# A change to a kernel

A Trainium2 kernel in raw Bass. Each change is traced through the code before it is run; then its result is given, and at the end why.

## The inputs

From the reference program:

~~~python
kernel_name = 'mk_macaron_d4_jaxref_r8_d0d5e8'
~~~

The reference program's inputs, by name, type and shape:

~~~text
L0_attn_src: float32 [16, 256, 128]
L0_attn_Wq: float32 [128, 128]
L0_attn_bq: float32 [128]
L0_attn_Wk: float32 [128, 128]
L0_attn_bk: float32 [128]
L0_attn_Wv: float32 [128, 128]
L0_attn_bv: float32 [128]
L0_attn_Wo: float32 [128, 128]
L0_attn_bo: float32 [128]
L0_ffn_wg: float32 [64, 128]
L0_ffn_shared_w1: float32 [768, 128]
L0_ffn_shared_w2: float32 [128, 384]
L0_ffn_expert_w1: float32 [64, 768, 128]
L0_ffn_expert_w2: float32 [64, 128, 384]
L1_attn_in_W: float32 [128, 128]
L1_attn_in_b: float32 [128]
L1_attn_log_dt: float32 [128]
L1_attn_C: float32 [128, 32, 2]
L1_attn_log_A_real: float32 [128, 32]
L1_attn_A_imag: float32 [128, 32]
L1_attn_D_skip: float32 [128]
L1_attn_glu_W: float32 [256, 128]
L1_attn_glu_b: float32 [256]
L1_attn_out_W: float32 [128, 128]
L1_attn_out_b: float32 [128]
L1_ffn_U1: float32 [128, 32]
L1_ffn_V1: float32 [32, 512]
L1_ffn_b1: float32 [512]
L1_ffn_U2: float32 [512, 32]
L1_ffn_V2: float32 [32, 128]
L1_ffn_b2: float32 [128]
L2_attn_Wq: float32 [128, 128]
L2_attn_Wk: float32 [128, 128]
L2_attn_Wv: float32 [128, 128]
L2_attn_Wo: float32 [128, 128]
L2_attn_global_token_indices: int32 [16]
L2_ffn_W1: float32 [512, 128]
L2_ffn_b1: float32 [512]
L2_ffn_W2: float32 [128, 512]
L2_ffn_b2: float32 [128]
L3_attn_ln_w: float32 [128]
L3_attn_ln_b: float32 [128]
L3_attn_in_proj_w: float32 [512, 128]
L3_attn_conv_w: float32 [256, 1, 4]
L3_attn_conv_b: float32 [256]
L3_attn_x_proj_w: float32 [40, 256]
L3_attn_dt_proj_w: float32 [256, 8]
L3_attn_dt_proj_b: float32 [256]
L3_attn_A_log: float32 [256, 16]
L3_attn_D: float32 [256]
L3_attn_out_proj_w: float32 [128, 256]
L3_ffn_qw: float32 [128, 128]
L3_ffn_qb: float32 [128]
L3_ffn_kw: float32 [128, 32]
L3_ffn_kb: float32 [32]
L3_ffn_vw: float32 [128, 32]
L3_ffn_vb: float32 [32]
L3_ffn_ow: float32 [128, 128]
L3_ffn_ob: float32 [128]
L3_ffn_gate_w: float32 [128, 8]
L3_ffn_w1: float32 [8, 128, 256]
L3_ffn_w2: float32 [8, 256, 128]
L3_ffn_norm1_w: float32 [128]
L3_ffn_norm2_w: float32 [128]
~~~

## The kernel

This version passes the check below. Parts that the changes do not touch are left out, as marked.

~~~python
from contextlib import ExitStack
import concourse.bass as bass
from concourse import mybir
F32 = mybir.dt.float32
BF16 = mybir.dt.bfloat16
U32 = mybir.dt.uint32
I32 = mybir.dt.int32
ALU = mybir.AluOpType
ACT = mybir.ActivationFunctionType
AX_X = mybir.AxisListType.X
P = 128
D = 128
TOKENS = 4096
SEQ = 256
TILES = TOKENS // P
TPG = 4
GROUPS = TILES // TPG
GT = TPG * P
# ... lines 19 to 23 left out
SLOTS = 10240
TABLES = 2
FAR = 65536.0
class Phase:
    left = []
    def __init__(self, nc, name):
        self.nc, self.name, self.ctx, self.sems = nc, name, ExitStack(), []
# ... lines 31 to 36 left out
    def sb(self, name, shape, dt=F32):
        return self.ctx.enter_context(self.nc.sbuf_tensor(f"{self.name}_{name}", shape, dt))
    def bank(self, name, dt=F32):
        return self.ctx.enter_context(self.nc.psum_tensor(f"{self.name}_{name}", [P, 512], dt))
    def sem(self, name):
        self.sems.append(self.nc.alloc_semaphore(f"{self.name}_{name}"))
        return self.sems[-1]
# ... lines 44 to 48 left out
def ahead(eng, n, unroll, front, body):
    front(0, 0, 0)
    def steps(i, last):
        for u in range(unroll):
            if u + 1 < unroll:
                front(i, u + 1, unroll * i + u + 1)
            elif not last:
                front(i + 1, 0, unroll * i + unroll)
            body(i, u, unroll * i + u)
    steps(0, False)
    if n // unroll > 2:
        with eng.Fori(1, n // unroll - 1) as i:
            steps(i, False)
    steps(n // unroll - 1, True)
def stream(eng, n, unroll, step):
    def steps(i, last):
        for u in range(unroll):
            def at(d, u=u):
                if u + d < unroll:
                    return i, u + d, unroll * i + u + d
                return None if last else (i + 1, u + d - unroll, unroll * i + u + d)
            step(at)
# ... lines 71 to 83 left out
def hold(eng, mark, sem, value):
    eng.wait_ge(sem, value)
    eng.sem_inc(mark, 1)
def first(k):
    return isinstance(k, int) and k == 0
class Rsqrt:
    def __init__(self, ph, c, name, n):
        self.nc, self.mark = ph.nc, c.mark_g
        self.v, self.y, self.t = (ph.sb(f"{name}_{s}", [P, n]) for s in "vyt")
        self.seeding, self.seeded, self.newton, self.solved = (
            ph.sem(f"{name}_{s}") for s in ("seeding", "seeded", "newton", "solved"))
    def dve(self, v, src, k, scale, eps):
        nc = self.nc
        nc.vector.tensor_scalar(self.v[:, :], src, scale, eps, ALU.mult, ALU.add).then_inc(self.seeding, 1)
# ... lines 98 to 101 left out
        nc.vector.tensor_scalar(self.y[:, :].bitcast(I32), self.t[:, :].bitcast(I32), -1.0, float(0x5F3759DF),
                                ALU.mult, ALU.add).then_inc(self.seeded, 1)
    def pool(self, g, k):
        nc, v, y, t = self.nc, self.v[:, :], self.y[:, :], self.t[:, :]
        g.wait_ge(self.seeded, k + 1)
        for i in range(3):
            n = 11 * k + 4 * i
            if i:
                g.wait_ge(self.newton, n)
            nc.gpsimd.tensor_tensor(t, y, y, ALU.mult).then_inc(self.newton, 1)
            g.wait_ge(self.newton, n + 1)
            nc.gpsimd.tensor_tensor(t, t, v, ALU.mult).then_inc(self.newton, 1)
            hold(g, self.mark, self.newton, n + 2)
# ... lines 115 to 120 stand in the diff
            k = unroll * i + u
# ... lines 122 to 135 stand in the diff
        self.xn = rows if rows is not None else [ph.sb(f"xn{i}", [P, TPG, D]) for i in range(2)]
        self.xnT = [ph.sb(f"xnT{i}", [P, GT]) for i in range(2)]
        self.bank = bank if bank is not None else ph.bank("front")
        if norm:
            self.st = ph.sb("st", [P, self.n, 6])
            self.mv = ph.sb("mv", [P, self.n, 2])
            if at_once:
                self.parts = [Rsqrt(ph, c, "ln0", TPG), Rsqrt(ph, c, "ln1", TILES - TPG)]
            else:
                self.rsqrt = Rsqrt(ph, c, "ln", self.n)
        self.stats = ph.sem("stats")
        self.moments = ph.sem("moments")
        self.rows_ready = ph.sem("rows_ready")
        self.turned = ph.sem("turned")
        self.xnT_ready = ph.sem("xnT_ready")
# ... lines 151 to 161 left out
    def dve_part(self, v, part):
        a, b = ((0, TPG), (TPG, TILES))[part]
        for t in range(a, b):
            self.nc.vector.bn_stats(self.st[:, t, :], self.x[:, t, :]).then_inc(self.stats, 1)
        v.wait_ge(self.stats, b)
        for t in range(a, b):
            self.nc.vector.bn_aggr(self.mv[:, t, :], self.st[:, t, :]).then_inc(self.moments, 1)
        v.wait_ge(self.moments, b)
        self.parts[part].dve(v, self.mv[:, a:b, 1], 0, 1.0, LN_EPS)
    def dve_stats(self, v, k):
        nc = self.nc
        n = self.n
        for t in range(n):
            nc.vector.bn_stats(self.st[:, t:t + 1, :], self.x[:, bass.ds(n * k + t, 1), :]).then_inc(self.stats, 1)
# ... lines 176 to 180 left out
    def dve_rows(self, v, k, p, free=None):
# ... lines 182 to 184 left out
        if not self.at_once:
            v.wait_ge(self.rsqrt.solved, k + 1)
        elif first(k):
            v.wait_ge(self.parts[0].solved, 1)
        else:
            v.wait_ge(self.parts[1].solved, 1)
        if free:
            free()
        for t in range(TPG):
            if not self.at_once:
                s, rs = slice(t, t + 1), self.rsqrt.y[:, t:t + 1]
            else:
                s = bass.ds(TPG * k + t, 1)
                rs = self.parts[0].y[:, t:t + 1] if first(k) else self.parts[1].y[:, bass.ds(TPG * (k - 1) + t, 1)]
# ... lines 199 to 212 stand in the diff
            self.rsqrt.pool(g, k)
    def pe(self, pe, k, p):
        pe.wait_ge(self.rows_ready, TPG * (k + 1))
        if not first(k):
            pe.wait_ge(self.xnT_ready, k)
        for t in range(TPG):
            m = self.nc.tensor.transpose(self.bank[:, t * P:(t + 1) * P], self.xn[p][:, t, 0:D], self.perm[:, :])
        m.then_inc(self.turned, 1)
    def act(self, a, k, p):
        a.wait_ge(self.turned, k + 1)
        if self.scale is None:
            self.nc.scalar.activation(self.xnT[p][:, :], self.bank[:, :], ACT.Copy).then_inc(self.xnT_ready, 1)
        else:
            self.nc.scalar.activation(self.xnT[p][:, :], self.bank[:, :], ACT.Identity, bias=self.bias,
                                      scale=self.scale).then_inc(self.xnT_ready, 1)
class Consts:
    pass
def setup(nc, c, w):
    with Phase(nc, "setup") as ph:
# ... lines 232 to 243 left out
        def _(g):
# ... lines 245 to 257 left out
            nc.gpsimd.iota(di[:, :], pattern=[[1, CHUNK]], base=TOKENS, channel_multiplier=0).then_inc(made, 1)
        @block.vector
        def _(v):
            for E in (64, 8):
                nc.vector.memset(c.blank[E][:, :, :], 0.0).then_inc(blank_made, 1)
# ... lines 263 to 281 left out
def lowrank_ffn(nc, c, name, w):
    with Phase(nc, name) as ph:
        R = 32
# ... lines 285 to 290 left out
        fr = Front(ph, c, c.x, at_once=True)
        pb, qb, ob = ph.bank("p"), ph.bank("q"), ph.bank("o")
        hb = [ph.bank(f"h{i}") for i in range(4)]
        (weights, half, biased, p_done, pT_ready, h_done, gelu_done, q_done, qT_ready, o_done, o_free) = (
            ph.sem(s) for s in ("weights", "half", "biased", "p_done", "pT_ready", "h_done", "gelu_done", "q_done",
# ... lines 296 to 337 left out
        def _(a):
            a.wait_ge(weights, 96)
            def gelu(k):
                a.wait_ge(h_done, k + 1)
                if k >= 2:
                    a.wait_ge(q_done, k - 1)
                for f in range(4):
                    nc.scalar.activation(hT[k % 2][:, f, :], hb[f][:, :], ACT.Gelu_apprx_tanh,
                                         bias=b1[:, f:f + 1]).then_inc(gelu_done, 1)
            def copy_p(k):
                a.wait_ge(p_done, k + 1)
                if k >= 2:
                    a.wait_ge(h_done, k - 1)
# ... lines 351 to 359 left out
        def _(pe):
# ... lines 361 to 369 left out
            def hidden(k):
# ... lines 371 to 376 left out
                m.then_inc(h_done, 1)
# ... lines 378 to 404 left out
def ternary_ffn(nc, c, name, w):
    with Phase(nc, name) as ph:
        w1, w2 = ph.sb("w1", [P, 512]), ph.sb("w2", [P, 4, D])
        b1, b2 = ph.sb("b1", [P, 4]), ph.sb("b2", [P, D])
        tmp, part = ph.sb("tmp", [P, 512]), ph.sb("part", [P, 2])
        scale = ph.sb("scale", [P, 2])
        hT = [ph.sb(f"hT{i}", [P, 4, GT]) for i in range(2)]
        fr = Front(ph, c, c.x, at_once=True)
        ob = ph.bank("o")
        hb = [ph.bank(f"h{i}") for i in range(4)]
        weights, half, biased, tern, sums, h_done, gelu_done, o_done, o_free = (
            ph.sem(s) for s in ("weights", "half", "biased", "tern", "sums", "h_done", "gelu_done", "o_done", "o_free"))
# ... lines 417 to 472 left out
        def _(a):
            def gelu(k, p, fs):
                for f in fs:
                    a.wait_ge(h_done, 4 * k + f + 1)
                    nc.scalar.activation(hT[p][:, f, :], hb[f][:, :], ACT.Gelu,
                                         bias=b1[:, f:f + 1]).then_inc(gelu_done, 1)
            def group(at):
                if at(1):
                    gelu(at(1)[2], at(1)[1], (0, 1))
                if at(2):
                    fr.act(a, at(2)[2], at(2)[1])
                if at(1):
                    gelu(at(1)[2], at(1)[1], (2, 3))
# ... lines 486 to 491 left out
        def _(pe):
# ... lines 493 to 495 left out
            def hidden(k, p, fs):
                pe.wait_ge(fr.xnT_ready, k + 1)
                for f in fs:
                    if not first(k):
                        pe.wait_ge(gelu_done, 4 * k - 3 + f)
                    nc.tensor.matmul(hb[f][:, :], w1[:, f * P:(f + 1) * P], fr.xnT[p][:, :], start=True,
                                     stop=True).then_inc(h_done, 1)
# ... lines 503 to 514 left out
            def group(at):
                i, u, k = at(0)
                if at(1):
                    hidden(at(1)[2], at(1)[1], (0, 1))
                output(k, u, (0, 1))
                if at(2):
                    fr.pe(pe, at(2)[2], at(2)[1])
                if at(1):
                    hidden(at(1)[2], at(1)[1], (2, 3))
                output(k, u, (2, 3))
# ... lines 525 to 528 left out
class FullAttention:
    NB, SUBS, LEAD, NX = 16, 8, 14, 7
    DK = 8
    def __init__(self, ph, c, wq, wk, wv, wo, bq=None, bk=None, bv=None, bo=None, addend=None, kept=None):
        def ring(name, n, shape, dt=F32):
            return [ph.sb(f"{name}{i}", shape, dt) for i in range(n)]
        self.nc, self.c, self.ph = ph.nc, c, ph
# ... lines 536 to 551 left out
        self.on, self.oT = ph.sb("on", [P, T]), ph.sb("oT", [P, T])
# ... lines 553 to 556 left out
        (self.made, self.stats, self.moments, self.shift_ready, self.rows, self.xb_ready, self.turned, self.xnT_ready, self.qk_done,
         self.qkT_ready, self.qk_in, self.v_done, self.v_ready) = (
            ph.sem(s) for s in ("made", "stats", "moments", "shift_ready", "rows", "xb_ready", "turned", "xnT_ready", "qk_done",
# ... lines 560 to 566 left out
    def steps(self):
        for b in range(-4, self.NB + 1):
            for u in range(self.SUBS):
                yield b, u
# ... lines 571 to 586 left out
    def pool_residual(self, g, n):
        if n >= self.NX:
            g.wait_ge(self.finished, n - self.NX + 1)
        g.wait_ge(self.rows, 2 * (n + 1))
# ... lines 591 to 653 left out
    def dve_shift(self, v, n):
        a, b = ((0, 2), (2, TILES))[n]
        v.wait_ge(self.ln[n].solved, 1)
# ... lines 657 to 659 left out
    def dve_rows(self, v, n):
        part = min(n, 1)
        v.wait_ge(self.ln[part].solved, 1)
# ... lines 663 to 707 left out
    def dve_divide(self, v, n):
        v.wait_ge(self.t_done, n + 1)
        rows = self.pb[:, :].rearrange("p (a c) -> p a c", c=32)
# ... lines 711 to 743 left out
    def act_normal(self, a, n):
        part = min(n, 1)
# ... lines 746 to 748 left out
        for t in range(2):
            at = 2 * n + t - 2 * part
            self.nc.scalar.activation(self.xn[n % 2][:, t, :], self.c.x[:, 2 * n + t, :], ACT.Identity,
                                      bias=self.shift[:, 2 * n + t:2 * n + t + 1],
                                      scale=self.ln[part].y[:, at:at + 1]).then_inc(self.rows, 1)
# ... lines 754 to 796 left out
    def act(self, a, more=None):
        for b, u in self.steps():
            if self.real(b):
                for k in range(2):
                    if not self.on_vector(2 * (8 * b + u) + k):
                        self.act_probs(a, 2 * (8 * b + u) + k)
            if u == 0 and self.real(b + 3):
                self.act_rows(a, b + 3)
            if u == 1 and self.real(b + 4) and self.kept is not None:
                self.act_normal(a, b + 4)
            if u == self.LAG - 2 and self.real(b - 1):
                self.act_sums(a, b - 1)
            if u == 2 and self.real(b + 3):
                self.act_queries_keys(a, b + 3)
            if u == 3 and self.real(b + 1):
                self.act_maxima(a, b + 1)
            if u == 6 and self.real(b - 1):
                self.act_back(a, b - 1)
            late = 16 * b + 2 * u - 1
            if 0 <= late < 16 * self.NB and self.on_vector(late):
                self.act_late_probs(a, late)
            if more:
                more(b, u)
# ... lines 820 to 875 left out
    def pe_scores(self, pe, sp, q, k):
# ... lines 877 to 882 left out
        rows = slice(32 * i, 32 * i + 32)
# ... lines 884 to 888 left out
    def pe_probs(self, pe, e, q, k):
# ... lines 890 to 898 left out
        rows = slice(32 * i, 32 * i + 32)
# ... lines 900 to 952 left out
class StateKernel:
# ... lines 954 to 959 left out
    def __init__(self, ph, w, kz):
        self.nc, self.w, self.kz = ph.nc, w, kz
        N, M = self.N, self.M
        self.ldt, self.cc, self.lar, self.ai, self.dsk = (ph.sb(n, s) for n, s in (
            ("ldt", [P, 1]), ("cc", [P, 2, N]), ("lar", [P, N]), ("ai", [P, N]), ("dsk", [P, 1])))
        self.mi, self.mf = ph.sb("mi", [P, M], I32), ph.sb("mf", [P, M])
        self.dt, self.ar = ph.sb("dt", [P, 1]), ph.sb("ar", [P, N])
        self.dr, self.di = ph.sb("dr", [P, N]), ph.sb("di", [P, N])
        self.argr, self.argi, self.turns, self.mag, self.sn, self.cs = (
            ph.sb(n, [P, N, M]) for n in ("argr", "argi", "turns", "mag", "sn", "cs"))
        self.nr, self.ni, self.tr, self.ti, self.den, self.t0, self.cr, self.ci = (
            ph.sb(n, [P, N]) for n in ("nr", "ni", "tr", "ti", "den", "t0", "cr", "ci"))
        self.pr, self.pi, self.pt = (ph.sb(n, [P, N, 16]) for n in ("pr", "pi", "pt"))
        self.big, self.big2 = ph.sb("big", [P, N, 256]), ph.sb("big2", [P, 4, 256])
        self.kk = ph.sb("kk", [P, W_KZ])
        self.loaded, self.placed, self.step, self.to_act, self.from_act, self.stored = (
            ph.sem(f"kz_{s}") for s in ("loaded", "placed", "step", "to_act", "from_act", "stored"))
# ... lines 977 to 1000 left out
    def steps(self, v):
# ... lines 1002 to 1030 left out
        for part in (self.C1, self.C2, self.C3):
# ... lines 1032 to 1101 left out
class BlockAttention:
    NB, DK, B = 16, 16, 64
    QK_IN, MX_IN, RING = 80, 16, 5
    def __init__(self, ph, c, wq, wk, wv, wo, bq, bk, bv, bo):
# ... lines 1106 to 1120 left out
        self.on, self.oT = ph.sb("on", [P, T]), ph.sb("oT", [P, T])
# ... lines 1122 to 1124 left out
        (self.made, self.stats, self.moments, self.rows, self.xb_ready, self.turned, self.xnT_ready, self.qk_done,
         self.qkT_ready, self.v_done, self.v_ready) = (
            ph.sem(s) for s in ("made", "stats", "moments", "rows", "xb_ready", "turned", "xnT_ready", "qk_done",
# ... lines 1128 to 1150 left out
    def pool_residual(self, g, n):
        g.wait_ge(self.rows, 2 * (n + 1))
# ... lines 1153 to 1190 left out
    def dve_rows(self, v, n):
        part = min(n, 1)
        v.wait_ge(self.ln[part].solved, 1)
        if n >= 2:
            v.wait_ge(self.turned, n - 1)
        for t in range(2):
            at = 2 * n + t - 2 * part
            self.nc.vector.tensor_scalar(self.xn[n % 2][:, t, :], self.c.x[:, 2 * n + t, :],
                                         self.mv[:, 2 * n + t, 0:1], self.ln[part].y[:, at:at + 1], ALU.subtract,
                                         ALU.mult).then_inc(self.rows, 1)
    def dve_maxima(self, v, n):
# ... lines 1202 to 1204 left out
        for i in range(4):
            self.nc.vector.tensor_reduce(self.mx[n % 2][:, :, 2 * i:2 * i + 2],
                                         self.strip[i][:, 0:2 * P].rearrange("p (t s k) -> p t s k", t=2, s=2),
                                         AX_X, ALU.max).then_inc(self.mx_ready, 1)
    def dve_divide(self, v, n):
        v.wait_ge(self.t_done, n + 1)
        rows = self.pb[:, :].rearrange("p (a c) -> p a c", c=32)
        self.nc.vector.reciprocal(self.rz[:, :], rows[:, :, 16]).then_inc(self.rz_ready, 1)
# ... lines 1213 to 1257 left out
    def act_queries_keys(self, a, n):
# ... lines 1259 to 1261 left out
        for x, (bias, s) in enumerate(((self.bq, self.DK ** -0.5), (self.bk, 1.0))):
            self.nc.scalar.activation(self.qkT[n % 2][:, x, :], self.fb[:, 2 * P * x:2 * P * x + 2 * P], ACT.Identity,
                                      bias=bias[:, 0:1], scale=s).then_inc(self.qkT_ready, 1)
# ... lines 1265 to 1290 left out
    def act(self, a, side):
        for b in range(-5, self.NB + 1):
            side(b)
            if self.real(b + 4):
                self.act_queries_keys(a, b + 4)
            if self.real(b):
                self.act_probs(a, b)
            if self.real(b - 1):
                self.act_back(a, b - 1)
            if self.real(b + 2):
                self.act_maxima(a, b + 2)
            if self.real(b + 5):
                self.act_rows(a, b + 5)
            if self.real(b):
                self.act_sums(a, b)
# ... lines 1306 to 1310 left out
    def pe_rows(self, pe, n):
        pe.wait_ge(self.rows, 2 * (n + 1))
# ... lines 1313 to 1317 left out
    def pe_strips(self, n, which):
        B = self.B
# ... lines 1320 to 1378 left out
    def pe_weigh(self, pe, n):
        B = self.B
# ... lines 1381 to 1384 left out
        for t in range(2):
            for s in range(2):
                for i in range(4):
                    for k in range(2):
                        rows, at = slice(B * k, B * k + B), (2 * t + s) * B
# ... lines 1390 to 1400 left out
    def pe(self, pe):
        for b in range(-5, self.NB + 1):
            if self.real(b + 2):
                self.pe_scores(pe, b + 2)
            if self.real(b + 4):
                self.pe_queries_keys(pe, b + 4)
            if self.real(b - 1):
                self.pe_turn(pe, b - 1)
            if self.real(b):
                self.pe_probs(pe, b)
            if self.real(b + 4):
                self.pe_values(pe, b + 4)
            if self.real(b - 1):
                self.pe_back(pe, b - 1)
            if self.real(b + 5):
                self.pe_rows(pe, b + 5)
            if self.real(b + 2):
                self.pe_maxima(pe, b + 2)
            if self.real(b):
                self.pe_weigh(pe, b)
            if self.real(b - 1):
                self.pe_out(pe, b - 1)
def block_attention(nc, c, name, w):
    with Phase(nc, name) as ph:
# ... lines 1425 to 1427 left out
        at = BlockAttention(ph, c, wq, wk, wv, wo, bqs, bk, bv[:, :, :].rearrange("p t d -> p (t d)"), bo)
# ... lines 1429 to 1448 left out
        def _(v):
            v.wait_ge(weights, 144)
            nc.vector.tensor_scalar(bqs[:, :], bq[:, :], at.DK ** -0.5, None, ALU.mult).then_inc(ready, 1)
            steps = sk.steps(v)
# ... lines 1453 to 1481 left out
        at = FullAttention(ph, c, wq, wk, wv, wo, addend=addend, kept=kept)
# ... lines 1483 to 1535 left out
class Mixture:
    def __init__(self, nc, ctx, name, E):
        self.E, self.R = E, D + E + 1
        self.rows = nc.dram_tensor(f"{name}_rows", (SLOTS, self.R), F32, kind="Internal").ap()
        self.tables = [nc.dram_tensor(f"{name}_table{i}", (TOKENS + DUMPS * SUB, D), F32, kind="Internal").ap()
                       for i in range(TABLES)]
        self.rows_cleared, self.tables_cleared = (
            ctx.enter_context(nc.semaphore(f"{name}_{n}_cleared")) for n in ("rows", "tables"))
    ROWS_CLEARED = 16 * (SLOTS // (P * CHUNK))
    TABLES_CLEARED = 16 * 2 * TABLES
def clear(c, sp, name):
# ... lines 1547 to 1551 left out
    for n in range(SLOTS // (P * CHUNK)):
        sp.dma_start(blocks[n], c.blank[m.E][:, :, :]).then_inc(m.rows_cleared, 16)
# ... lines 1554 to 1558 left out
class Shared:
    F = 3
    def __init__(self, ph, c, w1, w2):
        self.nc, self.c, self.w1, self.w2 = ph.nc, c, w1, w2
        self.hb = [[ph.bank(f"h{j}{i}") for i in range(2)] for j in range(2)]
        self.ob = ph.bank("o")
        self.sT, self.gT = ph.sb("sT", [P, 2, GT]), ph.sb("gT", [P, self.F, GT])
        self.h_done, self.silu_ready, self.gT_ready, self.o_done, self.o_free = (
            ph.sem(s) for s in ("h_done", "silu_ready", "gT_ready", "o_done", "o_free"))
    def pe_hidden(self, pe, k, xT, f):
        n = self.F * k + f
        pe.wait_ge(self.gT_ready, n + 1 if f > 1 else n + 1)
        for j in range(2):
            m = self.nc.tensor.matmul(self.hb[j][f % 2][:, :], self.w1[:, (self.F * j + f) * P:(self.F * j + f + 1) * P],
                                      xT[:, :], start=True, stop=True)
        m.then_inc(self.h_done, 1)
    def pe(self, pe, k, xT):
        for f in range(self.F):
            self.pe_hidden(pe, k, xT, f)
        pe.wait_ge(self.gT_ready, self.F * (k + 1) + 2)
        pe.wait_ge(self.o_free, k + 1)
        for t in range(TPG):
            for f in range(self.F):
# ... lines 1582 to 1594 stand in the diff
    def dve_gate(self, v, k, f):
        v.wait_ge(self.silu_ready, self.F * k + f + 1)
        self.nc.vector.tensor_tensor(self.gT[:, f, :], self.hb[0][f % 2][:, :], self.sT[:, n_par(k, f), :],
                                     ALU.mult).then_inc(self.gT_ready, 1)
    def dve_add(self, v, k):
        v.wait_ge(self.o_done, k + 1)
        xt = tiles4(self.c.x, k)
        self.nc.vector.scalar_tensor_tensor(out=xt, in0=self.ob[:, :].rearrange("p (t d) -> p t d", t=TPG), scalar=0.5,
                                            in1=xt, op0=ALU.mult, op1=ALU.add).then_inc(self.o_free, 1)
def n_par(k, f):
    return f % 2
def route(nc, c, name, w, source, m, gate, E, K, CAP, kind, shared=None):
    with Phase(nc, name) as ph:
        R = D + E + 1
        wg = ph.sb("wg", [P, E])
        DEPTH = 4
        row = [ph.sb(f"row{i}", [P, TPG, R]) for i in range(DEPTH)]
        rows = m.rows
        idx = [ph.sb(f"idx{i}", [P, TPG, K], U32) for i in range(DEPTH)]
        first_slot = ph.sb("first_slot", [P, E])
        lg, gates, slot, over = (ph.sb(s, [P, TPG, E]) for s in ("lg", "gates", "slot", "over"))
        top, topi, topf = ph.sb("top", [P, TPG, 8]), ph.sb("topi", [P, TPG, 8], U32), ph.sb("topf", [P, TPG * K])
        slotf, mx, total = ph.sb("slotf", [P, TPG * K]), ph.sb("mx", [P, TPG]), ph.sb("total", [P, TPG])
        hot, pick = ph.sb("hot", [P, TPG * K, E]), ph.sb("pick", [P, TPG * K, E])
        mask, cum = ph.sb("mask", [P, TPG, E], BF16), [ph.sb(f"cum{i}", [P, E], BF16) for i in range(2)]
        part = ph.sb("part", [P, E], BF16)
# ... lines 1621 to 1635 stand in the diff
        def _(sp):
            for dst, src in loads:
                sp.dma_start(dst[:], w[src]).then_inc(weights, 16)
            clear(c, sp, name[:-1])
            if name == "l0f1r":
                clear(c, sp, "l0f2")
            sp.wait_ge(weights, 16 * len(loads))
        @block.gpsimd
        def _(g):
# ... lines 1645 to 1664 stand in the diff
            nc.vector.memset(cum[0][:, :], 0.0).then_inc(consts, 1)
            fr.dve_start(v)
            if shared:
                sh.dve_init(v)
            STEPS = 19 if kind == "softmax" else 16
            def front(i, u, k):
# ... lines 1671 to 1678 stand in the diff
                    done[0] += 1 if len(ins) == 1 else 0
                    if wait:
                        v.wait_ge(steps, STEPS * k + done[0])
                v.wait_ge(l_done, k + 1)
                l3 = lb[:, 0:TPG * E].rearrange("p (t e) -> p t e", t=TPG)
                def spread(a):
                    return a.unsqueeze(2).to_broadcast([P, TPG, E])
                if kind == "softmax":
                    link(nc.vector.tensor_reduce(mx[:, :], l3, AX_X, ALU.max))
# ... lines 1688 to 1703 left out
                link(nc.vector.tensor_copy(topf[:, :].rearrange("p (t j) -> p t j", t=TPG), topi[:, :, 0:K]))
                link(nc.vector.tensor_tensor(hot[:, :, :],
                                             c.expert_id[:, 0:E].unsqueeze(1).to_broadcast([P, TPG * K, E]),
                                             topf[:, :].unsqueeze(2).to_broadcast([P, TPG * K, E]), ALU.is_equal))
                with nc.allow_low_precision("zeros and ones"):
                    nc.vector.tensor_reduce(mask[:, :, :], hot[:, :, :].rearrange("p (t j) e -> p t e j", t=TPG), AX_X,
                                            ALU.add).then_inc(masked, 1)
                v.wait_ge(masked, k + 1)
# ... lines 1712 to 1717 stand in the diff
                link(nc.vector.tensor_reduce(total[:, :], top[:, :, 0:K], AX_X, ALU.add))
                if kind == "softmax":
                    link(nc.vector.tensor_scalar(total[:, :], total[:, :], 2.0 ** -23, None, ALU.max))
                else:
                    link(nc.vector.tensor_scalar(total[:, :], total[:, :], 1e-6, None, ALU.add))
                link(nc.vector.reciprocal(total[:, :], total[:, :]))
                v.wait_ge(rows_free, k + 1)
                link(nc.vector.tensor_tensor(row[u][:, :, D:D + E], gates[:, :, :], spread(total[:, :]), ALU.mult),
                     wait=False)
                nc.vector.tensor_copy(row[u][:, :, R - 1:R], c.token_id[:, bass.ds(TPG * k, TPG)].unsqueeze(2)
                                      ).then_inc(steps, 1)
                done[0] += 1
                v.wait_ge(ranked, k + 1)
                r3 = rb[:, 0:TPG * E].rearrange("p (t e) -> p t e", t=TPG)
                link(nc.vector.tensor_scalar(over[:, :, :], r3, float(CAP), FAR, ALU.is_ge, ALU.mult), wait=False)
                link(nc.vector.tensor_tensor(slot[:, :, :], r3,
                                             first_slot[:, :].unsqueeze(1).to_broadcast([P, TPG, E]), ALU.add))
                link(nc.vector.tensor_tensor(slot[:, :, :], slot[:, :, :], over[:, :, :], ALU.add))
                link(nc.vector.tensor_tensor(pick[:, :, :].rearrange("p (t j) e -> p t j e", t=TPG),
                                             hot[:, :, :].rearrange("p (t j) e -> p t j e", t=TPG),
# ... lines 1738 to 1754 stand in the diff
                else:
                    a.wait_ge(l_done, k + 1)
                    nc.scalar.activation(lg[:, :, :], lb[:, 0:TPG * E].rearrange("p (t e) -> p t e", t=TPG),
                                         ACT.Sigmoid).then_inc(e_ready, 1)
# ... lines 1759 to 1771 stand in the diff
                for t in range(TPG):
                    m = nc.tensor.matmul(lb[:, t * E:(t + 1) * E], fr.xnT[u % 2][:, t * P:(t + 1) * P], wg[:, :],
                                         start=True, stop=True)
                m.then_inc(l_done, 1)
                if shared:
                    for f in range(2):
                        sh.pe_hidden(pe, k, fr.xnT[u % 2], f)
# ... lines 1779 to 1785 stand in the diff
                    for b in range(t):
# ... lines 1787 to 1792 stand in the diff
                    pe.wait_ge(sh.o_free, k + 1)
                    for t in range(TPG):
                        for f in range(3):
# ... lines 1796 to 1802 stand in the diff
        R = D + E + 1
        S = A * sub
        units = SLOTS // S
        PER = units // E
        w1 = [ph.sb(f"w1_{i}", [P, C1 * P]) for i in range(U)]
        w2 = [ph.sb(f"w2_{i}", [P, KC, D]) for i in range(U)]
        row = [ph.sb(f"row{i}", [sub, A, R]) for i in range(U)]
        xeT = [ph.sb(f"xeT{i}", [P, S]) for i in range(2)]
        sT = [ph.sb(f"sT{i}", [P, KC * S]) for i in range(2)]
        gT = [ph.sb(f"gT{i}", [P, KC * S]) for i in range(2)]
        y = [ph.sb(f"y{i}", [sub, A, D]) for i in range(2)]
        idx = [ph.sb(f"idx{i}", [sub, A], U32) for i in range(2)]
        xb = ph.bank("x")
        hb = [[ph.bank(f"h{i}{j}") for j in range(2)] for i in range(2)]
# ... lines 1817 to 1819 left out
        turned, xe_ready, h_done, s_ready, g_ready, o_done, y_ready, idx_ready = (
            ph.sem(s) for s in ("turned", "xe_ready", "h_done", "s_ready", "g_ready", "o_done", "y_ready", "idx_ready"))
# ... lines 1822 to 1843 left out
        def _(pe):
# ... lines 1845 to 1851 left out
            def hidden(i, u, n):
# ... lines 1853 to 1857 left out
                mm.then_inc(h_done, 1)
# ... lines 1859 to 1880 left out
        def _(a_):
# ... lines 1882 to 1884 left out
            def bend(i, u, n):
                p = u % 2
                a_.wait_ge(h_done, n + 1)
                if gated:
                    nc.scalar.activation(sT[p][:, :], hb[p][1][:, 0:KC * S], ACT.Silu).then_inc(s_ready, 1)
# ... lines 1890 to 1901 left out
        def _(v):
            def step(at):
                i, u, n = at(0)
                p = u % 2
                if gated:
                    v.wait_ge(s_ready, n + 1)
                    nc.vector.tensor_tensor(gT[p][:, :], hb[p][0][:, 0:KC * S], sT[p][:, :], ALU.mult).then_inc(g_ready, 1)
# ... lines 1909 to 1911 left out
                nc.vector.tensor_copy(idx[p][:, :], row[u % U][:, :, R - 1]).then_inc(idx_ready, 1)
# ... lines 1913 to 1918 left out
        def _(g):
            last_row = g.to_reg(TOKENS + DUMPS * SUB - 1)
            g.wait_ge(m.tables_cleared, m.TABLES_CLEARED)
            def step(at):
# ... lines 1923 to 1926 left out
                for a in range(A):
                    g.indirect_dma_start(out=tables[p], out_offset=bass.IndirectOffsetOnAxis(
                        ap=idx[p][:, a:a + 1], axis=0), in_=y[p][:, a, :], in_offset=None,
                        bounds_check=last_row, oob_is_err=True, compute_op=ALU.add).then_inc(added[p], 16)
# ... lines 1931 to 1933 left out
def combine(nc, c, name, tables, source=None, norm=None, w=None):
    with Phase(nc, name) as ph:
        DEPTH = 4
        acc = [ph.sb(f"acc{i}", [P, TABLES, GT]) for i in range(DEPTH)]
        s01, out = [ph.sb(f"s01{i}", [P, GT]) for i in range(2)], ph.sb("out", [P, GT])
        loaded = [ph.sem(f"loaded{i}") for i in range(DEPTH)]
        steps, free, weights, squared, scaled, applied = (
            ph.sem(s) for s in ("steps", "free", "weights", "squared", "scaled", "applied"))
# ... lines 1942 to 1948 left out
        def _(sp):
            if source is not None:
                sp.dma_start(nw[:, :], w[norm][0, :].partition_broadcast(P)).then_inc(weights, 16)
            def load(i, u):
                k = DEPTH * i + u
                if not isinstance(k, int) or k >= DEPTH:
                    sp.wait_ge(free, k - DEPTH + 1)
# ... lines 1956 to 1965 left out
        def _(a):
            def body(i, u, k):
                a.wait_ge(steps, k + 1)
                for t in range(TPG):
                    m = nc.scalar.activation(sq[u % 2][:, t, :], s01[u % 2][:, t * D:(t + 1) * D], ACT.Square,
                                             accum_out=ss[u % 2][:, t:t + 1])
                m.then_inc(squared, 1)
# ... lines 1973 to 1979 left out
        def _(v):
            if source is not None:
                v.wait_ge(weights, 16)
            def sums(i, u, k):
                if not isinstance(k, int) or k >= 2:
                    v.wait_ge(applied if source is None else scaled, k - 1)
# ... lines 1986 to 1988 left out
                if source is not None:
                    s3 = s01[u % 2][:, :].rearrange("p (t d) -> p t d", t=TPG)
                    nc.vector.tensor_tensor(s3, s3, tiles4(source, k), ALU.add).then_inc(steps, 1)
            def body(i, u, k):
                s3 = s01[u % 2][:, :].rearrange("p (t d) -> p t d", t=TPG)
                xt = tiles4(c.x, k)
                if source is None:
                    nc.vector.scalar_tensor_tensor(out=xt, in0=s3, scalar=0.5, in1=xt, op0=ALU.mult, op1=ALU.add
                                                   ).then_inc(applied, 1)
                    return
                v.wait_ge(rms[u % 2].solved, DEPTH // 2 * i + u // 2 + 1)
                out3 = out[:, :].rearrange("p (t d) -> p t d", t=TPG)
                if not first(k):
                    v.wait_ge(applied, k)
                for t in range(TPG):
                    m = nc.vector.scalar_tensor_tensor(out=out3[:, t, :], in0=s3[:, t, :], scalar=rms[u % 2].y[:, t:t + 1],
                                                       in1=nw[:, :], op0=ALU.mult, op1=ALU.mult)
                m.then_inc(scaled, 1)
                v.wait_ge(scaled, k + 1)
                nc.vector.scalar_tensor_tensor(out=xt, in0=out3, scalar=0.5, in1=xt, op0=ALU.mult, op1=ALU.add
                                               ).then_inc(applied, 1)
# ... lines 2010 to 2037 left out
def grouped_attention(nc, c, name, w, src):
    with Phase(nc, name) as ph:
# ... lines 2040 to 2042 left out
        at = FullAttention(ph, c, wq, wk, wv, wo, bq=bqs, bk=bk, bv=bv[:, :, :].rearrange("p t d -> p (t d)"), bo=bo)
# ... lines 2044 to 2063 left out
        def _(v):
# ... lines 2065 to 2075 left out
            def scale(n):
                v.wait_ge(rms.solved, n + 1)
# ... lines 2078 to 2090 left out
        def _(a):
            a.wait_ge(weights, 160)
            a.wait_ge(ready, 1)
            def squares(n):
                a.wait_ge(at.finished, n + 1)
                if n:
                    a.wait_ge(rms.seeded, n)
# ... lines 2098 to 2106 left out
class Convolution:
    CH, RING = 8, 12
    CHUNKS = D // CH
    def __init__(self, ph, kz):
        self.nc, self.kz = ph.nc, kz
        self.u = ph.sb("u", [P, D, 48])
        self.yT = ph.sb("yT", [P, TILES, P])
        self.top = [ph.sb(f"top{i}", [P, self.CH, SEQ]) for i in range(self.RING)]
        self.loaded = [ph.sem(f"loaded{i}") for i in range(self.CHUNKS)]
# ... lines 2116 to 2150 left out
        fr = Front(ph, c, c.x, perm=c.mirror, at_once=True)
# ... lines 2152 to 2215 left out
def s4d_mix(nc, c, name, w, cv):
    with Phase(nc, name) as ph:
        wg, wo, bg = ph.sb("wg", [P, 2 * D]), ph.sb("wo", [P, D]), ph.sb("bg", [P, 2])
        yb = [ph.bank(f"y{i}") for i in range(2)]
        DEPTH = 4
# ... lines 2221 to 2223 left out
        moved = [ph.sem(f"moved{i}") for i in range(DEPTH)]
# ... lines 2225 to 2228 left out
        def move(eng, n, places):
            for g in places:
                ch = 16 * n + 4 * g
                eng.dma_start(cv.yT[ch:ch + 4, :, :], ys[n % DEPTH][:, g, :]).then_inc(moved[n % DEPTH], 16)
# ... lines 2233 to 2317 left out
def mamba(nc, c, name, w):
    with Phase(nc, name + "m") as ph:
# ... lines 2320 to 2342 left out
        dbc, rest, parts = ph.sb("dbc", [P, GT]), ph.sb("rest", [P, GT]), rows_of("parts", None, BF16)
# ... lines 2344 to 2447 left out
        def _(a):
            A = nc.scalar
            def rows(k):
# ... lines 2451 to 2455 left out
                for t in range(TPG * k, TPG * (k + 1)):
                    at = hi - lo + t - lo
                    A.activation(xn[k % 2][:, t % TPG, :], c.x[:, t, :], ACT.Identity, bias=shift2[:, t:t + 1],
                                 scale=rs[part].y[:, at:at + 1]).then_inc(rows_ready, 1)
# ... lines 2460 to 2463 left out
            def residual(k):
                a.wait_ge(rows_ready, TPG * (k + 1))
                for t in range(TPG * k, TPG * (k + 1)):
                    m = A.activation(c.x[:, t, :], c.x[:, t, :], ACT.Identity, bias=shift[:, t:t + 1],
                                     scale=gain[:, t:t + 1])
# ... lines 2469 to 2760 left out
def program(nc, w, out, which=range(12)):
    Phase.left = []
    with ExitStack() as ctx:
        c = Consts()
        def sb(name, shape, dt=F32):
            return ctx.enter_context(nc.sbuf_tensor(name, shape, dt))
# ... lines 2767 to 2769 left out
        c.mark_v, c.mark_g, c.mark_a, c.mark_p = (
            ctx.enter_context(nc.semaphore(f"mark_{n}")) for n in ("vector", "gpsimd", "scalar", "tensor"))
# ... lines 2772 to 2777 left out
        for s, name, E in ((0, "l0f1", 64), (2, "l0f2", 64), (9, "l3f1", 8), (11, "l3f2", 8)):
# ... lines 2779 to 2788 left out
def layouts(a):
# ... lines 2790 to 2794 left out
    def row(v):
# ... lines 2796 to 2850 left out
~~~

## The check

Each version is built for the chip and then run in the instruction-level simulator with its race detector on. The run must end, and the outputs must be finite and agree with the reference within bounds. A version can fail by a data race, a semaphore race, a deadlock, NaN or inf, wrong values, a read of memory that it has not written, or a refusal by the build. The simulator fills memory that was never written with NaN and refuses most reads of bytes that still belong to an earlier tile.

## Change 1, to the kernel above

~~~diff
--- before.py
+++ after.py
@@ -115,6 +115,20 @@
             nc.gpsimd.tensor_scalar(t, t, -0.5, 1.5, ALU.mult, ALU.add).then_inc(self.newton, 1)
             g.wait_ge(self.newton, n + 3)
             nc.gpsimd.tensor_tensor(y, y, t, ALU.mult).then_inc(self.newton if i < 2 else self.solved, 1)
+    def dve_newton(self, v):
+        nc, w, y, t = self.nc, self.v[:, :], self.y[:, :], self.t[:, :]
+        v.wait_ge(self.seeded, 1)
+        for i in range(3):
+            n = 4 * i
+            if i:
+                v.wait_ge(self.newton, n)
+            nc.vector.tensor_tensor(t, y, y, ALU.mult).then_inc(self.newton, 1)
+            v.wait_ge(self.newton, n + 1)
+            nc.vector.tensor_tensor(t, t, w, ALU.mult).then_inc(self.newton, 1)
+            v.wait_ge(self.newton, n + 2)
+            nc.vector.tensor_scalar(t, t, -0.5, 1.5, ALU.mult, ALU.add).then_inc(self.newton, 1)
+            v.wait_ge(self.newton, n + 3)
+            nc.vector.tensor_tensor(y, y, t, ALU.mult).then_inc(self.newton if i < 2 else self.solved, 1)
 def weave(eng, n, unroll, group):
     def steps(i, last):
         for u in range(unroll):
@@ -122,14 +136,15 @@
             nxt = (i, u + 1, k + 1) if u + 1 < unroll else None if last else (i + 1, 0, k + 1)
             group((i, u, k), nxt)
     steps(0, False)
-    with eng.Fori(1, n // unroll - 1) as i:
-        steps(i, False)
+    if n // unroll > 2:
+        with eng.Fori(1, n // unroll - 1) as i:
+            steps(i, False)
     steps(n // unroll - 1, True)
 class Front:
-    def __init__(self, ph, c, x, rows=None, perm=None, norm=True, scale=None, bias=None, bank=None, at_once=False):
+    def __init__(self, ph, c, x, rows=None, perm=None, norm=True, scale=None, bias=None, bank=None, at_once=False, late=False):
         nc = ph.nc
         self.n = TILES if at_once else TPG
-        self.at_once = at_once
+        self.at_once, self.late = at_once, late
         self.nc, self.c, self.x, self.norm = nc, c, x, norm
         self.perm = perm if perm is not None else c.ident
         self.scale, self.bias = scale, bias
@@ -199,14 +214,14 @@
             nc.vector.tensor_scalar(self.xn[p][:, t:t + 1, 0:D], self.x[:, bass.ds(TPG * k + t, 1), :],
                                     self.mv[:, s, 0:1].rearrange("p t o -> p (t o)"), rs, ALU.subtract,
                                     ALU.mult).then_inc(self.rows_ready, 1)
-        if self.at_once and first(k):
+        if self.at_once and first(k) and not self.late:
             self.dve_part(v, 1)
     def dve_start(self, v):
         if self.norm and self.at_once:
             self.dve_part(v, 0)
     def pool_start(self, g):
         if self.norm and self.at_once:
-            for part in self.parts:
+            for part in self.parts[:1] if self.late else self.parts:
                 part.pool(g, 0)
     def pool(self, g, k):
         if self.norm and not self.at_once:
@@ -1582,13 +1597,12 @@
                 m = self.nc.tensor.matmul(self.ob[:, t * D:(t + 1) * D], self.gT[:, f, t * P:(t + 1) * P],
                                           self.w2[:, f, :], start=(f == 0), stop=(f == self.F - 1))
         m.then_inc(self.o_done, 1)
-    def act(self, a, k):
-        for f in range(self.F):
-            n = self.F * k + f
-            a.wait_ge(self.h_done, n + 1)
-            a.wait_ge(self.gT_ready, n + 1)
-            self.nc.scalar.activation(self.sT[:, n_par(k, f), :], self.hb[1][f % 2][:, :],
-                                      ACT.Silu).then_inc(self.silu_ready, 1)
+    def act(self, a, k, f):
+        n = self.F * k + f
+        a.wait_ge(self.h_done, n + 1)
+        a.wait_ge(self.gT_ready, n + 1)
+        self.nc.scalar.activation(self.sT[:, n_par(k, f), :], self.hb[1][f % 2][:, :],
+                                  ACT.Silu).then_inc(self.silu_ready, 1)
     def dve_init(self, v):
         v.sem_inc(self.gT_ready, 2)
         v.sem_inc(self.o_free, 1)
@@ -1621,15 +1635,16 @@
         if shared:
             sw1, sw2 = ph.sb("sw1", [P, 768]), ph.sb("sw2", [P, 3, D])
             sh = Shared(ph, c, sw1, sw2)
-        fr = Front(ph, c, source, norm=(kind == "softmax"), at_once=True)
+        fr = Front(ph, c, source, norm=(kind == "softmax"), at_once=True, late=True)
         lb, rb = ph.bank("logits"), ph.bank("rank")
         (weights, consts, row_ready, l_done, l_ready, e_ready, steps, masked, ranked, cum_ready, sent_ready) = (
             ph.sem(s) for s in ("weights", "consts", "row_ready", "l_done", "l_ready", "e_ready", "steps", "masked",
                                 "ranked", "cum_ready", "sent_ready"))
         full, leastf, least_ready = [ph.sb(f"full{i}", [P, 1], I32) for i in range(DEPTH)], ph.sb("leastf", [P, 1]), ph.sem(
             "least_ready")
-        sent, rows_free = ph.sem("sent"), ph.sem("rows_free")
+        sent, rows_free = [ph.sem(f"sent{i}") for i in range(2)], ph.sem("rows_free")
         PER = 16 * TPG * K
+        may_fill = TOKENS * K > SLOTS
         block = ph.block(drained=False)
         loads = [(wg, gate)] + ([(sw1, "L0_ffn_shared_w1"), (sw2, "L0_ffn_shared_w2")] if shared else [])
         @block.sync
@@ -1645,20 +1660,31 @@
             g.sem_inc(rows_free, DEPTH)
             last_slot = g.to_reg(SLOTS - 1)
             fr.pool_start(g)
+            def scatters(u, sent):
+                for t in range(TPG):
+                    for j in range(K):
+                        g.indirect_dma_start(out=rows, out_offset=bass.IndirectOffsetOnAxis(
+                            ap=idx[u][:, t, j:j + 1], axis=0), in_=row[u][:, t, :], in_offset=None,
+                            bounds_check=last_slot, oob_is_err=False).then_inc(sent, 16)
             def body(i, u, k):
                 hold(g, c.mark_g, row_ready, k + 1)
+                if not may_fill:
+                    g.wait_ge(sent_ready, k + 1)
+                    scatters(u, sent[k % 2])
+                    if not first(k):
+                        hold(g, c.mark_g, sent[1 - k % 2], PER * ((k + 1) // 2))
+                        g.sem_inc(rows_free, 1)
+                    return
                 hold(g, c.mark_g, sent_ready, 2 * (k + 1))
                 least = g.value_load(full[u][0:1, 0:1], min_val=0, max_val=TOKENS)
                 with g.If(least < CAP):
-                    for t in range(TPG):
-                        for j in range(K):
-                            g.indirect_dma_start(out=rows, out_offset=bass.IndirectOffsetOnAxis(
-                                ap=idx[u][:, t, j:j + 1], axis=0), in_=row[u][:, t, :], in_offset=None,
-                                bounds_check=last_slot, oob_is_err=False).then_inc(sent, 16)
-                    hold(g, c.mark_g, sent, PER * (k + 1))
+                    scatters(u, sent[0])
+                    hold(g, c.mark_g, sent[0], PER * (k + 1))
                 g.sem_inc(rows_free, 1)
             g.wait_ge(m.rows_cleared, m.ROWS_CLEARED)
             ahead(g, GROUPS, DEPTH, lambda i, u, k: fr.pool(g, k), body)
+            if not may_fill:
+                g.wait_ge(sent[1], PER * GROUPS // 2)
         @block.vector
         def _(v):
             nc.vector.tensor_scalar(first_slot[:, :], c.expert_id[:, 0:E], float(CAP), None, ALU.mult).then_inc(consts, 1)
@@ -1671,8 +1697,11 @@
                 if not isinstance(k, int) or k >= 2:
                     v.wait_ge(row_ready, k - 1)
                 fr.dve(v, k, u % 2)
-            def body(i, u, k):
+            def group(at, nxt):
+                i, u, k = at
                 done = [0]
+                if first(k):
+                    front(i, u, k)
                 def link(*ins, wait=True):
                     for x in ins:
                         x.then_inc(steps, 1)
@@ -1712,6 +1741,8 @@
                 with nc.allow_low_precision("counts up to 32"):
                     link(nc.vector.tensor_reduce(part[:, :], mask[:, :, :].rearrange("p t e -> p e t"), AX_X, ALU.add))
                     nc.vector.tensor_tensor(cum[1 - u % 2][:, :], cum[u % 2][:, :], part[:, :], ALU.add).then_inc(cum_ready, 1)
+                if nxt and not fr.norm:
+                    front(*nxt)
                 if shared:
                     for f in range(2):
                         sh.dve_gate(v, k, f)
@@ -1738,17 +1769,26 @@
                                              slot[:, :, :].unsqueeze(2).to_broadcast([P, TPG, K, E]), ALU.mult))
                 link(nc.vector.tensor_reduce(slotf[:, :], pick[:, :, :], AX_X, ALU.add))
                 assert done[0] == STEPS, done
-                nc.vector.tensor_reduce(leastf[:, :], rb[:, 0:E], AX_X, ALU.min).then_inc(least_ready, 1)
-                v.wait_ge(least_ready, k + 1)
-                nc.vector.tensor_copy(full[u][:, :], leastf[:, :]).then_inc(sent_ready, 1)
+                if may_fill:
+                    nc.vector.tensor_reduce(leastf[:, :], rb[:, 0:E], AX_X, ALU.min).then_inc(least_ready, 1)
+                    v.wait_ge(least_ready, k + 1)
+                    nc.vector.tensor_copy(full[u][:, :], leastf[:, :]).then_inc(sent_ready, 1)
                 nc.vector.tensor_copy(idx[u][:, :, :].rearrange("p t j -> p (t j)"), slotf[:, :]).then_inc(sent_ready, 1)
+                if fr.norm and first(k):
+                    fr.dve_part(v, 1)
+                    fr.parts[1].dve_newton(v)
+                if nxt and fr.norm:
+                    front(*nxt)
                 if shared:
                     sh.dve_gate(v, k, 2)
                     sh.dve_add(v, k)
-            ahead(v, GROUPS, DEPTH, front, body)
+            weave(v, GROUPS, DEPTH, group)
         @block.scalar
         def _(a):
-            def body(i, u, k):
+            def group(at, nxt):
+                i, u, k = at
+                if first(k):
+                    fr.act(a, k, u % 2)
                 if kind == "softmax":
                     a.wait_ge(l_ready, k + 1)
                     nc.scalar.activation(lg[:, :, :], lg[:, :, :], ACT.Exp).then_inc(e_ready, 1)
@@ -1759,13 +1799,21 @@
                 a.wait_ge(rows_free, k + 1)
                 nc.scalar.activation(row[u][:, :, 0:D], fr.xn[u % 2][:, :, :], ACT.Copy).then_inc(row_ready, 1)
                 if shared:
-                    sh.act(a, k)
-            ahead(a, GROUPS, DEPTH, lambda i, u, k: fr.act(a, k, u % 2), body)
+                    for f in range(2):
+                        sh.act(a, k, f)
+                if nxt:
+                    fr.act(a, nxt[2], nxt[1] % 2)
+                if shared:
+                    sh.act(a, k, 2)
+            weave(a, GROUPS, DEPTH, group)
         @block.tensor
         def _(pe):
             pe.wait_ge(weights, 16 * len(loads))
             pe.wait_ge(consts, 2)
-            def body(i, u, k):
+            def group(at, nxt):
+                i, u, k = at
+                if first(k):
+                    fr.pe(pe, k, u % 2)
                 pe.wait_ge(fr.xnT_ready, k + 1)
                 if not first(k):
                     pe.wait_ge(e_ready, k)
@@ -1779,7 +1827,7 @@
                 pe.wait_ge(masked, k + 1)
                 if not first(k):
                     pe.wait_ge(cum_ready, k)
-                    pe.wait_ge(sent_ready, 2 * k)
+                    pe.wait_ge(sent_ready, (2 if may_fill else 1) * k)
                 for t in range(TPG):
                     o = rb[:, t * E:(t + 1) * E]
                     nc.tensor.matmul(o, c.ones_b[:, :], cum[u % 2][:, :], start=True, stop=False)
@@ -1787,6 +1835,8 @@
                         nc.tensor.matmul(o, c.ones_b[:, :], mask[:, b, :], start=False, stop=False)
                     m = nc.tensor.matmul(o, c.below_b[:, :], mask[:, t, :], start=False, stop=True)
                 m.then_inc(ranked, 1)
+                if nxt:
+                    fr.pe(pe, nxt[2], nxt[1] % 2)
                 if shared:
                     sh.pe_hidden(pe, k, fr.xnT[u % 2], 2)
                     pe.wait_ge(sh.gT_ready, 3 * (k + 1) + 2)
@@ -1796,7 +1846,7 @@
                             m = nc.tensor.matmul(sh.ob[:, t * D:(t + 1) * D], sh.gT[:, f, t * P:(t + 1) * P],
                                                  sw2[:, f, :], start=(f == 0), stop=(f == 2))
                     m.then_inc(sh.o_done, 1)
-            ahead(pe, GROUPS, DEPTH, lambda i, u, k: fr.pe(pe, k, u % 2), body)
+            weave(pe, GROUPS, DEPTH, group)
 def experts(nc, c, name, w, m, w1d, w2d, E, C1, KC, A, gated, sub=SUB, U=4):
     rows, tables = m.rows, m.tables
     with Phase(nc, name) as ph:
~~~

### Trace

1. Hunks in order.
   - `Rsqrt` gains `dve_newton`: v, y, t and sems seeded, newton, solved, on the vector queue.
   - `weave` gets a trip-count guard.
   - `Front` gets `late`. With it, `dve_rows` no longer calls `dve_part(v, 1)` and `pool_start` solves only part 0.
   - `Shared.act` takes one `f`.
   - `route`: `late=True`, `sent` becomes a pair, and `may_fill` is added.
   - Pool: `scatters`, with an unconditional two-deep path when `may_fill` is false.
   - Vector, scalar, tensor: `ahead` becomes `weave`, so the next group's front moves inside the current group. `sent_ready` counts 1 or 2 per group.

2. Is any index symbolic, such as `sent[k % 2]`? TILES = 32, GROUPS = 8 and DEPTH = 4, so n // unroll = 2. In both `ahead` and `weave` the `Fori` is skipped by `> 2`. k runs 0..3 and 4..7 as Python ints. In `weave`, u=3 of the first pass gives nxt (1, 0, 4), and k=7 gives None. Each front runs once: 0 by `first(k)`, 1..7 by nxt.

3. `dve_newton` counts. i=0 has increments 1, 2, 3 with waits 1, 2, 3, and the y product makes 4. i=1 waits 4, then reaches 5, 6, 7, 8. i=2 waits 8, reaches 11, and its y product increments `solved` to 1. Every dependent pair has a wait, which matters because the Trainium skill says the DRAIN does not make a same-engine read-after-write safe. The start waits `seeded` 1, incremented by the write of y. v was written earlier with `seeding`; the wait on it would be in lines 98 to 101, left out. All operands are fp32 SBUF tiles of [P, 28], legal for VectorE, and `w` there is only a local name for v.

4. Who writes `parts[1].y` before the first read? At k=0 the vector queue runs `dve_part(v, 1)`, then `dve_newton`, then `front(*nxt)` for k=1. That front waits `parts[1].solved` 1, which the same queue has already issued. Pool no longer runs part 1, so `solved` and `newton` each have one incrementer. `stats` goes from 4 to 32 and the wait is b = 32; `moments` is the same. For the unnormed kind, `fr.norm` guards both calls, so the absent `parts` is not touched.

5. Does late statistics work read altered x? `sh.dve_add(v, 0)` writes tiles 0..3 at the end of group 0. `bn_stats` on tiles 4..31 is issued before it, and `moments` 32 was waited. Rows of group k+1 are read before `dve_add(k)`, which writes only group k. No overlap arises.

6. Pool's new path. k=0: scatter to sent[0], no wait, no increment. k=1: scatter to sent[1], wait sent[0] ≥ PER·1, rows_free 5. k=2: sent[0], wait sent[1] ≥ PER·(3//2)=PER. k=3: wait sent[0] ≥ 2·PER, for groups 0 and 2. k=7: wait sent[0] ≥ 4·PER, for groups 0, 2, 4, 6. The closing wait is sent[1] ≥ PER·8//2 = 4·PER, for 1, 3, 5, 7. The skill warns that two in-flight DMAs on one semaphore blur its count. Here every wait asks for the full total issued on that semaphore, since the next group on that parity follows the wait.

7. Reuse of row[u] and idx[u]. Group k's writers wait `rows_free, k + 1`. The value starts at 4 and becomes 4+j after body j, so k+1 needs body k-3, which waited out the scatters of k-4. For k=4: value 5, body 1, group 0 landed. For k=7: value 8, body 4, group 3 landed. idx is written after that same vector wait, so its old readers are finished.

8. Is the row complete before the shorter `sent_ready` wait? Columns 0:D come from ACT under `row_ready`. Gates and token columns increment `steps`. The slot add that follows `over` waits a count including them before idx is written. idx itself increments `sent_ready` once, so k+1 is exact. PE's wait `1 * k` likewise follows all reads of rb by group k-1, each consumed by a later `steps` wait. With `may_fill` the values stay at 2.

9. Is dropping the `If` right in value? It only skipped scatters once all experts were full. Then every slot has FAR = 65536 added, beyond `last_slot` with `oob_is_err=False`, so an unconditional scatter writes nothing extra. Two groups in flight write distinct ranks, since cum carries the counts; there is no common row.

10. Cycle check, shared case, middle k=3. PE emits logits, hidden 0 and 1, rank, then `fr.pe(4)` waiting rows_ready 20. Vector emits gates 0 and 1, the slot work, then front(4), waiting row_ready 3 (ACT's copy of group 2, past). ACT does row copy 3, silu 0 and 1, then `fr.act(4)` on turned 5, then silu 2. Silu 2 needs hidden 2, which PE issues after `fr.pe(4)` with gT_ready 3·3+3 = 12 = 2+10, meaning gate (3,0). Vector's gate 2 comes after front(4). Each chain points backwards. ACT's row copy needs rows_free 4, available at the start. At k=7 nxt is None on all three queues, and at k=0 vector's front waits only pool's part 0.

11. Shared banks. Hidden (k,2) reuses h0 after gate (k,0), which itself waited silu 0. Hidden (k+1,0) reuses h0 and nominally asks only 3k+4, which does not cover gate (k,2). The earlier PE wait of `3 * (k + 1) + 2` before the output covers it: gates through 3k+2 are complete. sT slot 0 is protected the same way through h_done.

12. Ring of two for xn and xnT; the front bank is single. `fr.pe(k+1)` waits xnT_ready k+1, so ACT has finished reading the bank. ACT's write of xnT[(k+1)%2] waits turned k+2, and PE issued hidden (k-1,2) before those transposes; the skill says matmuls complete in program order. Vector's rows k+1 wait row_ready k, and that ACT copy follows `fr.act(k-1)`, hence the transposes of k-1. cum and mask are rewritten after `ranked` of the earlier group.

13. Remaining: `link` still totals STEPS, since the statistics and Newton work use other semaphores. One semaphore is added and no buffer. Setup of `fr.dve` for the unnormed kind is left out; its move after `cum_ready` keeps the row_ready k wait, met by the previous group.

14. Weighing: no count, ring or queue order came out wrong. The riskiest new access is the overlapping scatter of two groups against reuse of row[u] and idx[u], closed by `hold(g, c.mark_g, sent[1 - k % 2], PER * ((k + 1) // 2))` before the `rows_free` increment. The version is expected to pass; the residual doubt lies in the left-out lines.

Verdict before the run: it passes the check (chance of passing: 86 in 100).

### Result

The version passed the check. It also gave the right result on a Trainium2 chip.

## Why change 1 passed

A near version failed with a semaphore race:

~~~text
SemaphoreRace: Pool (I-23967) waits for semaphore $122 l3f1r_sent >= 128, which can be met by Pool (I-23947) (incremented it to 16), Pool (I-23948) (incremented it to 32), Pool (I-23949) (incremented it to 48), Pool (I-23950) (incremented it to 64), Pool (I-23951) (incremented it to 80), Pool (I-23952) (incremented it to 96), Pool (I-23953) (incremented it to 112), Pool (I-23954) (incremented it to 128) and also by Pool (I-23958) (incremented it to 144), Pool (I-23959) (incremented it to 160), Pool (I-23960) (incremented it to 176), Pool (I-23961) (incremented it to 192), Pool (I-23962) (incremented it to 208), Pool (I-23963) (incremented it to 224), Pool (I-23964) (incremented it to 240), P [cut]
~~~

From that version to this one:

~~~diff
--- before.py
+++ after.py
@@ -1643,5 +1643,5 @@
         full, leastf, least_ready = [ph.sb(f"full{i}", [P, 1], I32) for i in range(DEPTH)], ph.sb("leastf", [P, 1]), ph.sem(
             "least_ready")
-        sent, rows_free = ph.sem("sent"), ph.sem("rows_free")
+        sent, rows_free = [ph.sem(f"sent{i}") for i in range(2)], ph.sem("rows_free")
         PER = 16 * TPG * K
         may_fill = TOKENS * K > SLOTS
@@ -1661,5 +1661,5 @@
             last_slot = g.to_reg(SLOTS - 1)
             fr.pool_start(g)
-            def scatters(u):
+            def scatters(u, sent):
                 for t in range(TPG):
                     for j in range(K):
@@ -1671,7 +1671,7 @@
                 if not may_fill:
                     g.wait_ge(sent_ready, k + 1)
-                    scatters(u)
+                    scatters(u, sent[k % 2])
                     if not first(k):
-                        hold(g, c.mark_g, sent, PER * k)
+                        hold(g, c.mark_g, sent[1 - k % 2], PER * ((k + 1) // 2))
                         g.sem_inc(rows_free, 1)
                     return
@@ -1679,11 +1679,11 @@
                 least = g.value_load(full[u][0:1, 0:1], min_val=0, max_val=TOKENS)
                 with g.If(least < CAP):
-                    scatters(u)
-                    hold(g, c.mark_g, sent, PER * (k + 1))
+                    scatters(u, sent[0])
+                    hold(g, c.mark_g, sent[0], PER * (k + 1))
                 g.sem_inc(rows_free, 1)
             g.wait_ge(m.rows_cleared, m.ROWS_CLEARED)
             ahead(g, GROUPS, DEPTH, lambda i, u, k: fr.pool(g, k), body)
             if not may_fill:
-                g.wait_ge(sent, PER * GROUPS)
+                g.wait_ge(sent[1], PER * GROUPS // 2)
         @block.vector
         def _(v):
~~~

The riskiest place is Pool's new path when `may_fill` is false, where two groups of scatters are in flight. Body k issues `scatters(u, sent[k % 2])`, then waits only for group k-1 before `g.sem_inc(rows_free, 1)` lets `row` and `idx` be reused. The line that keeps it right is `hold(g, c.mark_g, sent[1 - k % 2], PER * ((k + 1) // 2))`. Group k adds nothing to that semaphore, and the threshold is everything issued on it so far. The next group of that parity is issued only after the wait.

The near version used one `sent` and `hold(g, c.mark_g, sent, PER * k)` after the scatters of group k. For `l3f1r` the message's 128 is PER = 16·4·2, so K = 2, and 4096·2 = 8192 is below SLOTS. At k=1 eight increments of group 0 reach 128, but those of group 1 (144, 160 and on) were already issued and can meet the wait as well. The message states this race.

The DMA page gives the chip's side: a DMA's sixteen engines finish independently, so a later transfer's increments can fill the count before an earlier one lands. The near version on a chip: not run. The older conditional path shared one semaphore safely because it waited for PER·(k+1), all issued, before the next group.

The trace in hindsight. The forecast was right. Step 6 decided it: the waits at k=1, 2, 3 and 7 are PER, PER, 2·PER and 4·PER, each the full total on its semaphore, and the closing wait is 4·PER for groups 1, 3, 5 and 7. Step 7's reuse distance also holds: k=4 needs body 1, which waited for group 0. Step 3 leaned on lines left out for the wait on `seeding`, and step 13 on the unseen unnormed `fr.dve`; the pass raises no objection to either on the inputs run. The chip run gave the right result.

To carry over. When a DMA wait is moved behind the issue of the next batch, check that its threshold equals everything issued so far on that semaphore, or that each increment beyond it is ordered after the counted ones. If the newer batch increments it too without that order, and the wait is for the older batch alone, each batch in flight needs its own.
